# A change to a kernel

A Trainium2 kernel in raw Bass. Each change is traced through the code before it is run; then its result is given, and at the end why.

## The inputs

From the reference program:

~~~python
kernel_name = 'mk_cond_seq_d2_seqx_r8_4e9589'
~~~

The reference program's inputs, by name, type and shape:

~~~text
x: float32 [16, 128, 144]
cond_1152: float32 [16, 144]
L0_cond_w_adaln: float32 [144, 864]
L0_cond_b_adaln: float32 [864]
L0_cond_w_qkv: float32 [144, 432]
L0_cond_b_qkv: float32 [432]
L0_cond_w_proj: float32 [144, 144]
L0_cond_b_proj: float32 [144]
L0_cond_w_gate: float32 [144, 4]
L0_cond_w1: float32 [4, 144, 576]
L0_cond_b1: float32 [4, 576]
L0_cond_w2: float32 [4, 576, 144]
L0_cond_b2: float32 [4, 144]
L1_cond_ln1_w: float32 [144]
L1_cond_ln1_b: float32 [144]
L1_cond_wq: float32 [144, 144]
L1_cond_wk: float32 [144, 144]
L1_cond_wv: float32 [144, 144]
L1_cond_wo: float32 [144, 144]
L1_cond_wo_b: float32 [144]
L1_cond_ln2_w: float32 [144]
L1_cond_ln2_b: float32 [144]
L1_cond_fc1_w: float32 [144, 576]
L1_cond_fc1_b: float32 [576]
L1_cond_fc2_w: float32 [576, 144]
L1_cond_fc2_b: float32 [144]
L1_cond_ada_w: float32 [144, 864]
L1_cond_ada_b: float32 [864]
~~~

## The kernel

This version passes the check below. Parts that the changes do not touch are left out, as marked.

~~~python
from contextlib import ExitStack
import concourse.bass as bass
from concourse import mybir
ALU = mybir.AluOpType
ACT = mybir.ActivationFunctionType
AX = mybir.AxisListType
F32 = mybir.dt.float32
F32R = mybir.dt.float32r
BF16 = mybir.dt.bfloat16
P = 128
BATCH, SEQ, C = 16, 128, 144
HEADS, HD = 16, 9
EXPERTS, HID = 4, 576
SCALE = HD ** -0.5
EPS = (1e-6, 1e-5)
CM = P
CR = C - CM
SLOT = 32
NS = P // SLOT
G = 4
NG = BATCH // G
GT = G * SEQ
PAIRS = 2
HP = HEADS // PAIRS
HB = HP // 2
LEAD = 4
RING = 5
NP = PAIRS * BATCH
GP = PAIRS * G
OW = HD + 1
PARTS = 3
SROWS = PARTS * PARTS * HD
MROWS = SROWS + 2
CT = HD * HEADS
ROWS8 = 8 * HEADS
VW = 32
MT0 = EXPERTS * HID // P
MT1 = 5
MSET = (0, 1, 3, 4)
def build(nc, x, cond, w_adaln, b_adaln, w_qkv, b_qkv, w_proj, b_proj, w_gate, w1, b1, w2, b2,
          ln1_w, ln1_b, wq, wk, wv, wo, wo_b, ln2_w, ln2_b, fc1_w, fc1_b, fc2_w, fc2_b,
          ada_w, ada_b, out):
    qk_dram = nc.dram_tensor("qk_scratch", [2 * NG, 2, G, PARTS, CT, SEQ], BF16).ap()
    gate_dram = nc.dram_tensor("gate_scratch", [2, 2, BATCH, C], F32).ap()
    with ExitStack() as ctx:
        def sb(name, shape, dt=F32):
            return ctx.enter_context(nc.sbuf_tensor(name, shape, dt))
        def sem(name):
            return ctx.enter_context(nc.semaphore(name))
        s_pair = ctx.enter_context(nc.psum_tensor("s_pair", [P, 1024], F32))
        st_pair = ctx.enter_context(nc.psum_tensor("st_pair", [P, 1024], F32))
        bank = [s_pair[:, 0:512], s_pair[:, 512:1024], st_pair[:, 0:512], st_pair[:, 512:1024]]
        bank += [ctx.enter_context(nc.psum_tensor(f"bank{i}", [P, 512], F32))[:, :] for i in range(4, 8)]
        O_BANK, PREP, SMALL = (4, 5), bank[6], bank[7]
        REST_BANK = {0: bank[3], 1: bank[1], 3 * NG + 1: bank[1], 3 * NG + 2: bank[1], 3 * NG + 3: bank[1]}
        HALF = 3 * C
        MOD_BANK = (bank[0][:, 0:P], PREP[:, 0:P])
        MODT_BANK = ((bank[1], bank[4]), (bank[2], SMALL))
        QK_BANK = ((PREP, bank[1], bank[2]), (PREP, bank[4], bank[5]), (PREP,) * 3, (PREP,) * 3,
                   (PREP, bank[1], bank[2]), (PREP, bank[2], bank[3]), (PREP,) * 3, (PREP,) * 3)
        V_BANK = ((bank[3], SMALL),) + ((PREP, PREP),) * 3 + ((PREP, bank[3]),) + ((PREP, PREP),) * 3
        DOWN_BANK = bank[4], bank[5], SMALL
        xs = sb("xs", [P, BATCH * C])
        ident = sb("ident", [P, P])
        identb = sb("identb", [P, P], BF16)
        stats = sb("stats", [P, G, 6])
        msum, mdif, sq2, mean, vdif, vown = [sb(n, [P, G]) for n in
                                             "msum mdif sq2 mean vdif vown".split()]
        rstd = sb("rstd", [P, G])
        var_eps = sb("var_eps", [P, G])
        minus_half = sb("minus_half", [P, G])
        xn = sb("xn", [P, G, CM])
        xr = sb("xr", [P, G, NS, SLOT])
        h32 = sb("h32", [P, GT])
        hhi = sb("hhi", [P, GT], F32R)
        hlo = sb("hlo", [P, GT], F32R)
        r32 = sb("r32", [P, GT])
        hR = sb("hR", [P, GT], F32R)
        a_main = sb("a_main", [P, 4, BATCH])
        b_main = sb("b_main", [P, 4, BATCH])
        a_rest = sb("a_rest", [P, 4, BATCH])
        b_rest = sb("b_rest", [P, 4, BATCH])
        mask = sb("mask", [P, 2])
        low_slots = sb("low_slots", [P, 1])
        lnm = sb("lnm", [P, 4])
        lnr = sb("lnr", [P, 4])
        c_nat = sb("c_nat", [BATCH, C + 1])
        cT = sb("cT", [P, BATCH])
        cTr = sb("cTr", [CR + 1, BATCH])
        mod_sb = sb("mod_sb", [BATCH, 2, HALF])
        c_tmp = mod_sb[:, 0, :]
        g_att = sb("g_att", [P, G, C])
        g_mlp = sb("g_mlp", [P, G, C])
        sq = [sb(f"sq{l}", [P, 3 * C]) for l in range(2)]
        sqr = [sb(f"sqr{l}", [P, 3 * C]) for l in range(2)]
        bw = sb("bw", [P, EXPERTS, C])
        wqk_hi = [sb(f"wqk_hi{l}", [P, 2 * C], F32R) for l in range(2)]
        wqk_lo = [sb(f"wqk_lo{l}", [P, 2 * C], F32R) for l in range(2)]
        wqk_r = [sb(f"wqk_r{l}", [P, 2 * C], F32R) for l in range(2)]
        wv_r = [sb(f"wv_r{l}", [P, C], F32R) for l in range(2)]
        wo_m = [sb(f"wo_m{l}", [P, C]) for l in range(2)]
        wo_r = [sb(f"wo_r{l}", [P, C]) for l in range(2)]
        N0, N1 = EXPERTS * HID, HID
        w1_hi = sb("w1_hi", [P, N0], F32R)
        w1_lo = sb("w1_lo", [P, N0], F32R)
        w1_r = sb("w1_r", [P, N0], F32R)
        f1_hi = sb("f1_hi", [P, N1], F32R)
        f1_lo = sb("f1_lo", [P, N1], F32R)
# ... lines 109 to 113 left out
        wg_r = sb("wg_r", [P, EXPERTS], F32R)
        w2_sb = sb("w2_sb", [P, EXPERTS * MT1, C])
        f2_sb = sb("f2_sb", [P, MT1, C])
        b2_sb = sb("b2_sb", [P, EXPERTS, C])
        hid = sb("hid", [P, MT0 * GT])
        hid4 = sb("hid4", [P, GT])
        NA = 6 * C
        ada_m = [hid[:, (2 * l) * NA:(2 * l + 1) * NA] for l in range(2)]
        ada_r = [hid[0:CR + 1, (2 * l + 1) * NA:(2 * l + 2) * NA] for l in range(2)]
        o = 4 * NA
        s1 = hid[:, o:o + N0]
        s1r = hid[:, o + N0:o + 2 * N0]
        o += 2 * N0
        sf = hid[:, o:o + N1]
        sfr = hid[:, o + N1:o + 2 * N1]
        parts = sb("parts", [P, 3, G, PARTS, SEQ], BF16)
        resid = sb("resid", [P, GT])
        QA = sb("QA", [P, G, HEADS, SEQ], BF16)
        KA = sb("KA", [P, G, HEADS, SEQ], BF16)
        HQ = HEADS * SEQ // 2
        fifth = [hid[:, i * HQ:(i + 1) * HQ].bitcast(BF16).rearrange("p (h t) -> p h t", h=HEADS)
                 for i in range(2)]
        QAs = [QA[:, j, :, :] for j in range(G)] + [fifth[0]]
        KAs = [KA[:, j, :, :] for j in range(G)] + [fifth[1]]
        V = sb("V", [P, 2 * G, HEADS, OW])
# ... lines 139 to 146 left out
        first_resid = (resid, osb, pr[:, 1, 0:GT])
        later_resid = (resid, hid[:, 2 * HQ:2 * HQ + GT], hid[:, 2 * HQ + GT:2 * HQ + 2 * GT])
        rinv = sb("rinv", [P, HEADS])
        an = sb("an", [P, 2 * P])
# ... lines 151 to 167 left out
        names = """rest_zero ld_x0 ld_x ld_c ld_ada0 ld_ada1 ld_ln ld_qkv0 ld_qkv1 ld_wo ld_s1 ld_w1 ld_f1 ld_w2
# ... lines 169 to 172 left out
            proj_mm att_t x_att g_att_ld0 g_att_ld1 g_mlp_ld gate_x cw_b mix_s mod_read
            gl_mm gl_c lg_T gate_s gate_e cw_s b2_s w1_mm gelu w2_mm acc_s acc_g x_mlp
            f1_mm f1_gelu f2_mm f2_t st_out""".split()
        s = {n: sem(n) for n in names}
        qk_ld = [sem(f"qk_ld{j}") for j in range(RING)]
        half_ld = [sem(f"half_ld{h}") for h in range(PAIRS)]
        def need(eng, name, value):
            if isinstance(value, int) and value <= 0:
                return
            eng.wait_ge(s[name], value)
        def xt(t):
            return xs[:, t * C:(t + 1) * C]
        def prep_order(L, p):
            a0 = NG * L
# ... lines 187 to 268 left out
            if p in (NP - 3, NP - 1):
                late.append(("UP_PE", (L, 0, (p - NP + 3) // 2)))
            return pre, first, mid, late, post
        def attention_step(L, p):
            B0, P0 = BATCH * L, NP * L
# ... lines 274 to 311 left out
        UP_EARLY = 5
        def prologue(L):
            if L == 1:
                return
            yield "STATS", 1
            for t in range(PARTS):
# ... lines 318 to 362 left out
        def mlp_order(L, g):
# ... lines 364 to 367 left out
            if g > 0:
                yield "G_MLP", NG * L + g
            tiles = MT0 if L == 0 else MT1
            for m in range(tiles):
                if L == 0 and m == 4:
# ... lines 373 to 405 left out
            if L == 1:
                between = {0: [("APPLY", (n + 2, (0, 1)))] if ahead else [],
                           1: [("SPLIT_R", n + 1)] if more else [],
                           2: [("APPLY", (n + 2, (2, 3)))] if ahead else []}
            elif g < NG - 2:
                between = {0: [("STATS", n + 2)], 2: [("MOMENTS", n + 2)], 4: [("APPLY", (n + 2, (0, 1)))],
                           6: [("APPLY", (n + 2, (2, 3)))]}
            elif g == NG - 2:
                between = {0: [("QK", (a, t)) for t in range(3)]
                           + [("PART_R", (a, 0)), ("PART_B", (a, 0)), ("STORE", (a, 0))],
# ... lines 416 to 431 left out
        def program():
            for L in range(2):
                yield from prologue(L)
                for p in range(-LEAD if L == 0 else 0, NP):
                    yield from attention_step(L, p)
                yield from attention_end(L)
                for g in range(NG):
                    yield from mlp_order(L, g)
        def rows(t):
            return P if t > 0 else 2 * HEADS
        def by_batch(tile, n):
            return tile[0:n, :].rearrange("c (j t) -> c j t", j=G)
        def resid_of(a, t):
            return (first_resid if a % NG < 2 else later_resid)[t]
        def slot_of(B):
            return B % BATCH % RING
        def uses_of_slot(B):
            in_layer = (BATCH - 1 - slot_of(B)) // RING + 1
            return B // BATCH * in_layer + B % BATCH // RING + (0 if slot_of(B) == 0 else 1)
        def max_landed(B):
            if B % BATCH == 0:
                return "m_first", 16 * (B // BATCH + 1)
            return "m_ld", 16 * (B - B // BATCH)
        def last_in_slot(B):
            b = B % BATCH
            if b >= RING:
                return B - RING
            return -1 if B < BATCH else max(n for n in range(BATCH) if n % RING == b)
        def phase(n):
            if n in (2 * NG - 1, 2 * NG):
                return (2, 0) if n == 2 * NG - 1 else (1, NG - 1)
            return n // NG, n % NG
        def place(ph, g):
            n = NG * ph + g
            return 4 * NG - 1 - n if n in (2 * NG - 1, 2 * NG) else n
        def values_before(n):
            ph, g = phase(n)
            if ph % 2 == 0:
                return 2 * (NG * (ph // 2) + g)
            return 2 * NG * (ph // 2 + 1) + (2 if n == 2 * NG else 0)
        def need_inputs_used(eng, n):
            ph, g = phase(n - 1)
            need(eng, "v_mm", values_before(n))
            if n > 0 and ph % 2:
                need(eng, *(("w1_mm", MT0 * (g + 1)) if ph == 1 else ("f1_mm", MT1 * (g + 1))))
        def split_by_pool(n):
            ph, g = phase(n)
            return ph % 2 == 0 and g > 1
        def piece(k):
            return slice(k * HID, (k + 1) * HID)
        WPIECES = 10
        NADA = 16 * 3
        QK_LOADS = 16 * (1 + PARTS)
        NW2 = 16 * (2 * EXPERTS + 4)
        NLN = 16 * (4 + 4 * NS)
        NQKV = (16 * (1 + 2 * NS), 16 * (3 + 3 * NS))
        block = ctx.enter_context(nc.Block())
        @block.sync
        def _(sp):
# ... lines 491 to 494 left out
            def load_ada(L, w, b):
                done = s[f"ld_ada{L}"]
                sp.dma_start(ada_m[L], w[0:CM, :]).then_inc(done, 16)
                sp.dma_start(ada_r[L][0:CR, :], w[CM:C, :]).then_inc(done, 16)
                sp.dma_start(ada_r[L][CR:CR + 1, :], b.unsqueeze(0)).then_inc(done, 16)
# ... lines 500 to 531 left out
            def late_loads():
                for i, v in enumerate((ln1_w, ln1_b, ln2_w, ln2_b)):
# ... lines 534 to 538 left out
                    if odd:
                        sp.dma_start(w2_sb[half:P, m, :], w2[i, 0:half, :]).then_inc(s["ld_w2"], 16)
                    else:
                        sp.dma_start(w2_sb[0:half, m + 4, :], w2[i, 4 * P:HID, :]).then_inc(s["ld_w2"], 16)
                    yield
                    sp.dma_start(lnm[:, i:i + 1], v[0:CM].unsqueeze(1)).then_inc(s["ld_ln"], 16)
# ... lines 545 to 566 left out
            def store_parts(a, t):
                sp.wait_ge(s["part_c"], 3 * a + t + 1)
                if t > 0:
                    sp.dma_start(qk_dram[a, t - 1, 0, :, 0:ROWS8, :].rearrange("p c t -> c p t"),
                                 parts[0:ROWS8, t, 0, :, :]).then_inc(s["scr_w"], 16)
                    return
                for which in range(2):
                    sp.dma_start(qk_dram[a, which, :, :, ROWS8:CT, :].rearrange("j p c t -> c (j p) t"),
                                 parts[which * HEADS:(which + 1) * HEADS, t, :, :, :]
                                 .rearrange("c j p t -> c (j p) t")).then_inc(s["scr_w"], 16)
            def store_rest(a, t):
                sp.wait_ge(s["part_c"], 3 * a + t + 1)
                sp.dma_start(qk_dram[a, t - 1, 1:, :, 0:ROWS8, :].rearrange("j p c t -> c (j p) t"),
                             parts[0:ROWS8, t, 1:, :, :].rearrange("c j p t -> c (j p) t")
                             ).then_inc(s["scr_rest"], 16)
# ... lines 582 to 606 left out
            def load_half(h):
                need(sp, "scr_w", 64)
                rows3, heads = PARTS * HD, slice(HP * h, HP * (h + 1))
                sp.dma_start(QAs[0][0:SROWS, heads, :],
                             qk_dram[0, 0, 0].rearrange("p (d h) t -> (p d) h t", h=HEADS)[:, heads, :]
                             .rearrange("r h t -> r (h t)").unsqueeze(1)
                             .to_broadcast([rows3, PARTS, HP * SEQ])).then_inc(half_ld[h], 16)
                for p in range(PARTS):
                    r = p * rows3
                    sp.dma_start(KAs[0][r:r + rows3, heads, :].rearrange("p h t -> p (h t)"),
                                 qk_dram[0, 1, 0].rearrange("b (d h) t -> d b h t", h=HEADS)[:, :, heads, :]
                                 .rearrange("d b h t -> d b (h t)")).then_inc(half_ld[h], 16)
            def store_max(B):
                sp.wait_ge(s["mt_c"], B + 1)
                sp.dma_start(QAs[slot_of(B)][SROWS:MROWS, :, :], mT[:, :]).then_inc(s["m_ld"], 16)
            def load_gate_att(a, half):
                L, t = a // NG, G * (a % NG) + 2 * half
                need(sp, "x_att", G * (a - 1) + 2 * half + 2)
                if a % NG == 0 and half == 0:
                    sp.wait_ge(s["gate_st"], 16 * (L + 1))
                sp.dma_start(g_att[:, 2 * half:2 * half + 2, :],
                             gate_dram[L, 0, t:t + 2, :].partition_broadcast(P)).then_inc(s[f"g_att_ld{half}"], 16)
            def load_gate_mlp(m):
                L, t = m // NG, G * (m % NG)
                need(sp, "x_mlp", G * m)
                sp.dma_start(g_mlp[:, :, :],
                             gate_dram[L, 1, t:t + G, :].partition_broadcast(P)).then_inc(s["g_mlp_ld"], 16)
            def store_gates(L):
                sp.wait_ge(s["gate_c"], 2 * L + 2)
                sp.dma_start(gate_dram[L].rearrange("w b c -> b w c"),
                             mod_sb[:, :, 2 * C:]).then_inc(s["gate_st"], 16)
            def store_out(g):
                for t, n in ((G * g, G),) if g < NG - 1 else ((G * g, G - 1), (BATCH - 1, 1)):
                    sp.wait_ge(s["x_mlp"], BATCH + t + n)
                    sp.dma_start(out.rearrange("b p c -> p b c")[:, t:t + n, :],
                                 xs[:, t * C:(t + n) * C].rearrange("p (b c) -> p b c", c=C)).then_inc(s["st_out"], 16)
# ... lines 643 to 667 left out
        def _(pool):
# ... lines 669 to 684 left out
            def inverse_deviation(n):
                pool.wait_ge(s["aggr_s"], n + 1)
                gp.tensor_tensor(rstd[:, :], var_eps[:, :], minus_half[:, :],
                                 ALU.pow).then_inc(s["rstd_s"], 1)
            def main_split(n):
                pool.wait_ge(s["h_hi"], n + 1)
                gp.tensor_tensor(hlo[:, :], h32[:, :], hhi[:, :].bitcast(F32), ALU.subtract).then_inc(s["h_lo"], 1)
                pool.wait_ge(s["h_lo"], n + 1)
            def rest_split(n):
                pool.wait_ge(s["r_hi"], n + 1)
                half = slice(2 * SLOT, P)
                gp.tensor_tensor(hR[half, :], r32[half, :], hR[half, :].bitcast(F32),
                                 ALU.subtract).then_inc(s["h_ready"], 1)
                pool.wait_ge(s["h_ready"], n + 1)
            def part_c(a, t):
                n = rows(t)
                pool.wait_ge(s["part_b"], 3 * a + t + 1)
                gp.tensor_tensor(parts[0:n, t, :, 2, :], by_batch(resid_of(a, t), n), parts[0:n, t, :, 1, :],
                                 ALU.subtract).then_inc(s["part_c"], 1)
                pool.wait_ge(s["part_c"], 3 * a + t + 1)
            def max_split(B):
                pool.wait_ge(s["max_s"], PAIRS * (B + 1))
                need(pool, "mt_mm", B)
                gp.tensor_copy(mp[:, 0, :], mx[:, :]).then_inc(s["msplit"], 1)
                pool.wait_ge(s["msplit"], 2 * B + 1)
                gp.tensor_tensor(mp[:, 1, :], mx[:, :], mp[:, 0, :], ALU.subtract).then_inc(s["msplit"], 1)
                pool.wait_ge(s["msplit"], 2 * B + 2)
            def residual_sum(B):
                t = B % BATCH
                pool.wait_ge(s["att_t"], B + 1)
                need(pool, "x_mlp", B // BATCH * BATCH)
                gp.tensor_tensor(xt(t), xt(t), tmp[:, :], ALU.add).then_inc(s["x_att"], 1)
                pool.wait_ge(s["x_att"], B + 1)
            def expert_bias(g):
                if g == 0:
                    pool.wait_ge(s["ld_w2"], NW2)
                for j in range(G):
# ... lines 722 to 732 left out
                    pool.wait_ge(s["b2_s"], 3 * t + 2)
                    need(pool, "acc_s", 4 * (t - G) + 1)
                    gp.tensor_tensor(bias4[:, j, :], bw2[:, 0, :], bw2[:, 1, :],
                                     ALU.add).then_inc(s["b2_s"], 1)
# ... lines 737 to 739 left out
            gp.memset(beat[:, :, :, :], 0.0)
            gp.memset(w2_sb[:, MT1 - 1:MT1 + 1, :], 0.0)
            gp.memset(w2_sb[:, 3 * MT1 - 1:3 * MT1 + 1, :], 0.0)
            gp.memset(mp_pad[:, :], 0.0)
            gp.memset(an[:, CM:2 * P], 0.0).then_inc(s["padded"], 1)
# ... lines 745 to 763 left out
        def _(act):
            sc = nc.scalar
            def h_main(n):
                ph, g = phase(n)
                need(act, "v_mm", values_before(n))
                need(act, "h_ready", n)
                if g == 0:
                    act.wait_ge(s["mod_read"], ph + 1)
                need(act, "T_done", 2 * n + 1)
                for j in range(G):
                    t = G * g + j
                    last = sc.activation(h32[:, j * SEQ:(j + 1) * SEQ], PREP[:, j * SEQ:(j + 1) * SEQ],
                                         ACT.Identity, bias=b_main[:, ph, t:t + 1], scale=a_main[:, ph, t:t + 1])
                last.then_inc(s["h_main"], 1)
            def h_rest(n):
                ph, g = phase(n)
                need(act, "T_done", 2 * n + 2)
                src = REST_BANK.get(n, PREP)
                for j in range(G):
                    t = G * g + j
                    last = sc.activation(r32[:, j * SEQ:(j + 1) * SEQ], src[:, j * SEQ:(j + 1) * SEQ],
                                         ACT.Identity, bias=b_rest[:, ph, t:t + 1], scale=a_rest[:, ph, t:t + 1])
                last.then_inc(s["h_rest"], 1)
            def h_round(n):
                need_inputs_used(act, n)
                act.wait_ge(s["h_main"], n + 1)
                sc.copy(hhi[:, :], h32[:, :]).then_inc(s["h_hi"], 1)
            def rest_round(n):
                act.wait_ge(s["h_rest"], n + 1)
                sc.copy(hR[:, :], r32[:, :]).then_inc(s["r_hi"], 1)
            def part_a(a, t, src):
                n = rows(t)
                if t < 2:
                    need(act, *(("scr_w", 64 * a) if t == 0 else ("scr_rest", 32 * a)))
                act.wait_ge(s["qk_mm"], 3 * a + t + 1)
                sc.copy(parts[0:n, t, :, 0, :], by_batch(src, n)).then_inc(s["part_a"], 1)
            def part_b(a, t):
                n = rows(t)
                act.wait_ge(s["part_r"], 3 * a + t + 1)
                sc.copy(parts[0:n, t, :, 1, :], by_batch(resid_of(a, t), n)).then_inc(s["part_b"], 1)
            def v_out(a, k, src):
                act.wait_ge(s["v_mm"], 2 * a + k + 1)
                if a == 0 and k == 0:
                    act.wait_ge(s["pooled"], 4)
                need(act, "pv_mm", GP * (a - 2) + PAIRS * 2 * (k + 1))
                b = G * (a % 2) + 2 * k
                sc.copy(V[:, b:b + 2, :, 0:HD].rearrange("p j h d -> p (j h) d"),
                        src[:, 0:2 * C].rearrange("p (h d) -> p h d", d=HD)).then_inc(s["v_ready"], 1)
            def m_out(B):
                act.wait_ge(s["mt_mm"], B + 1)
                need(act, *max_landed(B - 1))
                sc.copy(mT[:, :], SMALL[0:2 * HEADS, 0:SEQ // 2].bitcast(BF16)).then_inc(s["mt_c"], 1)
            def store_first_max(B):
                act.wait_ge(s["mt_c"], B + 1)
                sc.dma_start(QAs[slot_of(B)][SROWS:MROWS, :, :], mT[:, :]).then_inc(s["m_first"], 16)
            def exp_pair(Pn):
                act.wait_ge(s["st_mm"], Pn + 1)
                need(act, "pv_mm", Pn - 1)
                if Pn == NP:
                    act.wait_ge(s["acc_s"], 4 * BATCH)
                if Pn % NP == 1:
                    act.wait_ge(s["part_c"], 3 * NG * (Pn // NP) + 6)
                sc.activation(pr[:, Pn % 2, :], st_pair[:, :], ACT.Exp, scale=SCALE).then_inc(s["exp_s"], 1)
            def o_out(B):
                need(act, "pv_mm", PAIRS * (B + 1))
                need(act, "o_T", B)
                if B % BATCH == 0:
                    act.wait_ge(s["part_c"], 3 * NG * (B // BATCH) + 6)
                sc.copy(osb[:, :], bank[O_BANK[B % 2]][:, :]).then_inc(s["o_ev"], 1)
            def a_out(B):
                o_bank = bank[O_BANK[B % 2]]
                need(act, "a_T", B + 1)
                need(act, "proj_mm", B)
                sc.copy(aT[:, :], o_bank[:, 0:2 * SEQ]).then_inc(s["a_c"], 1)
            def mod_out(L, half):
                act.wait_ge(s["mod_mm"], 2 * L + half + 1)
                need(act, "gate_st", 16 * L)
                sc.copy(mod_sb[:, half, :], MODT_BANK[L][half][0:BATCH, 0:HALF]).then_inc(s["gate_c"], 1)
            def round_weights(k):
                if k == 0:
# ... lines 844 to 846 left out
                if k < 4:
                    last = sc.copy(w1_hi[:, piece(k)], s1[:, piece(k)])
                elif k < 8:
                    last = sc.copy(w1_r[:, piece(k - 4)], s1r[:, piece(k - 4)])
                elif k == 8:
                    act.wait_ge(s["ld_f1"], 16 * (1 + 2 * NS))
                    sc.copy(f1_hi[:, :], sf)
# ... lines 854 to 858 left out
            def gelu(L, g, m):
                if L == 0:
# ... lines 861 to 865 left out
                    act.wait_ge(s["w1_mm"], MT0 * g + m + 1)
                    sc.activation(hid[:, m * GT:(m + 1) * GT], bank[m % 4][:, :],
                                  ACT.Gelu_apprx_tanh).then_inc(s["gelu"], 1)
                    return
                if m == 0:
                    need(act, "w2_mm", 8 * NG)
                    need(act, "f2_mm", G * g)
                act.wait_ge(s["f1_mm"], MT1 * g + m + 1)
                n = P if m < 4 else HID - 4 * P
                dst = hid[:, m * GT:(m + 1) * GT] if m < 4 else hid4[0:n, :]
                sc.activation(dst, bank[m % 4][0:n, :], ACT.Gelu).then_inc(s["f1_gelu"], 1)
            def logits_out(g):
                act.wait_ge(s["gl_mm"], g + 1)
                need(act, "lg_T", g)
                sc.copy(lgT[:, :], SMALL[0:EXPERTS, :]).then_inc(s["gl_c"], 1)
            act.wait_ge(s["ld_c"], 16)
            sc.activation(c_tmp[:, C:2 * C], c_nat[:, 0:C], ACT.Exp, scale=-1.0).then_inc(s["silu"], 1)
            act.wait_ge(s["zeroed"], 1)
            for dst in (s1r, sfr):
                for c in range(0, dst.shape[1], 3 * C):
                    n = min(3 * C, dst.shape[1] - c)
                    last = sc.copy(dst[:, c:c + n], sqr[1][:, 0:n])
            last.then_inc(s["rest_zero"], 1)
            act.wait_ge(s["cond_T"], 1)
# ... lines 890 to 933 left out
        def _(dve):
            v = nc.vector
            done = [0]
            def step(ins):
                done[0] += 1
                ins.then_inc(s["mod_done"], 1)
                dve.wait_ge(s["mod_done"], done[0])
            def weights(L):
                dve.wait_ge(s["ld_qkv%d" % L], NQKV[L])
                need(dve, "part_c", 3 * NG * L)
                need(dve, "o_T", BATCH * L)
                for src, dst in ((sq[L], wp32), (sqr[L], wr32)):
                    sv = src[:, 0:2 * C].rearrange("p (w h d) -> p w d h", w=2, d=HD)
                    for w in range(2):
                        v.tensor_copy(dst[:, w * ROWS8:(w + 1) * ROWS8].rearrange("p (d h) -> p d h", d=8),
                                      sv[:, w, 0:8, :])
                    last = v.tensor_copy(dst[:, 2 * ROWS8:2 * C].rearrange("p (w h) -> p w h", w=2),
                                         sv[:, :, 8, :])
                step(last)
# ... lines 953 to 958 left out
            def value_weights(L):
                step(v.tensor_copy(wv_r[L][:, :], sqr[L][:, 2 * C:3 * C]))
                v.scalar_tensor_tensor(wv_r[L][:, :], wv_r[L][:, :].bitcast(F32), low_slots[:, 0:1],
                                       sqr[L][:, 2 * C:3 * C], ALU.mult,
                                       ALU.add).then_inc(s["v_weights"], 1)
                dve.wait_ge(s["v_weights"], L + 1)
            def first_rest(n):
                dve.wait_ge(s["T_done"], 2 * n + 2)
                need(dve, "h_ready", n)
                src = REST_BANK[n]
                for j in range(G):
                    t = G * n + j
                    last = v.tensor_scalar(r32[:, j * SEQ:(j + 1) * SEQ], src[:, j * SEQ:(j + 1) * SEQ],
                                           a_rest[:, 0, t:t + 1], b_rest[:, 0, t:t + 1], ALU.mult, ALU.add)
                last.then_inc(s["h_rest"], 1)
            def first_part_c(a, t):
                dve.wait_ge(s["part_b"], 3 * a + t + 1)
                dve.wait_ge(s["part_c"], 3 * a + t)
                v.tensor_tensor(parts[:, t, :, 2, :], by_batch(resid_of(a, t), P), parts[:, t, :, 1, :],
                                ALU.subtract).then_inc(s["part_c"], 1)
# ... lines 979 to 996 left out
            def split_weights(k):
                if k < 4:
                    dve.wait_ge(s["wsplit"], k + 1)
                    last = v.tensor_tensor(w1_lo[:, piece(k)], s1[:, piece(k)], w1_hi[:, piece(k)].bitcast(F32),
                                           ALU.subtract)
                elif k < 8:
                    dve.wait_ge(s["wsplit"], k + 1)
                    rest = w1_r[:, piece(k - 4)]
                    last = v.scalar_tensor_tensor(rest, rest.bitcast(F32), low_slots[:, 0:1],
                                                  s1r[:, piece(k - 4)], ALU.mult, ALU.add)
                elif k == 8:
                    dve.wait_ge(s["wsplit"], 9)
                    v.tensor_tensor(wg_lo[:, :], sg[:, :], wg_hi[:, :].bitcast(F32), ALU.subtract)
# ... lines 1010 to 1017 left out
            def batch_stats(n):
                ph, g = phase(n)
                if ph == 0:
                    dve.wait_ge(s["ld_x0" if g == 0 else "ld_x"], 16)
                elif ph == 2:
                    need(dve, "x_mlp", G * g + G)
                else:
                    need(dve, "x_att", BATCH * (ph // 2) + G * g + G)
                need(dve, "sums_s", n)
                for j in range(G):
                    last = v.bn_stats(stats[:, j, :], xt(G * g + j))
                last.then_inc(s["stats_s"], 1)
# ... lines 1030 to 1057 left out
            def main_split(n):
                dve.wait_ge(s["h_hi"], n + 1)
                v.tensor_tensor(hlo[:, :], h32[:, :], hhi[:, :].bitcast(F32), ALU.subtract).then_inc(s["h_lo"], 1)
            def rest_split(n):
                dve.wait_ge(s["r_hi"], n + 1)
                half = slice(2 * SLOT, P)
                v.tensor_tensor(hR[half, :], r32[half, :], hR[half, :].bitcast(F32),
                                ALU.subtract).then_inc(s["h_ready"], 1)
            def part_r(a, t, src):
                n = rows(t)
                dve.wait_ge(s["part_a"], 3 * a + t + 1)
                if a % NG == 0 and t > 0:
                    need(dve, *(("o_T", BATCH * (a // NG)) if t == 1 else ("pv_mm", NP * (a // NG))))
                else:
                    need(dve, "part_c", 3 * (a - 1) + t + 1)
                v.tensor_tensor(by_batch(resid_of(a, t), n), by_batch(src, n), parts[0:n, t, :, 0, :],
                                ALU.subtract).then_inc(s["part_r"], 1)
            def row_max(Pn):
                B, h = Pn // PAIRS, Pn % PAIRS
                dve.wait_ge(s["s_mm"], Pn + 1)
                if h == 0:
                    need(dve, "msplit", 2 * B)
                src = st_pair if Pn in (1, 3) else s_pair
                v.tensor_reduce(mx[:, HP * h:HP * (h + 1)], src[:, :].rearrange("p (h k) -> p h k", k=SEQ),
                                AX.X, ALU.max).then_inc(s["max_s"], 1)
            def normalise(B):
                o_bank = bank[O_BANK[B % 2]]
                need(dve, "o_T", B + 1)
                ov = o_bank[:, :].rearrange("p (h w) -> p h w", w=SLOT)
                v.reciprocal(rinv[:, :], ov[:, :, HD]).then_inc(s["rinv_s"], 1)
                dve.wait_ge(s["rinv_s"], B + 1)
                need(dve, "a_T", B)
                v.tensor_tensor(an[:, 0:C].rearrange("p (h d) -> p h d", d=HD), ov[:, :, 0:HD],
                                rinv[:, :].unsqueeze(2).to_broadcast([P, HEADS, HD]),
                                ALU.mult).then_inc(s["an_s"], 1)
                dve.wait_ge(s["an_s"], B + 1)
            def attention_residual(B):
                a, j = B // G, B % G
                dve.wait_ge(s["proj_mm"], B + 1)
                need(dve, "x_att", B)
                if j % 2 == 0:
                    need(dve, f"g_att_ld{j // 2}", 16 * (a + 1))
                v.tensor_tensor(tmp[:, :], bank[O_BANK[B % 2]][:, 0:C], g_att[:, j, :],
                                ALU.mult).then_inc(s["att_t"], 1)
            def gating(g):
                n = 4 * g
                need(dve, "lg_T", g + 1)
                need(dve, "cw_b", g)
                v.tensor_copy(lg[:, :, :].rearrange("p j e -> p (j e)"),
                              SMALL[:, 0:G * EXPERTS]).then_inc(s["gate_s"], 1)
                dve.wait_ge(s["gate_s"], n + 1)
                v.tensor_reduce(lmax[:, :], lg[:, :, :], AX.X, ALU.max)
                for e in range(EXPERTS):
                    for lo, hi, op in ((0, e, ALU.is_gt), (e + 1, EXPERTS, ALU.is_ge)):
                        if lo < hi:
                            last = v.tensor_tensor(beat[:, e, :, lo:hi],
                                                   lg[:, :, e:e + 1].to_broadcast([P, G, hi - lo]),
                                                   lg[:, :, lo:hi], op)
                last.then_inc(s["gate_s"], 1)
                dve.wait_ge(s["gate_s"], n + 2)
                v.tensor_tensor(dl[:, :, :], lg[:, :, :],
                                lmax[:, :].unsqueeze(2).to_broadcast([P, G, EXPERTS]),
                                ALU.subtract).then_inc(s["gate_e"], 1)
                v.tensor_reduce(cnt[:, :, :], beat[:, :, :, :].rearrange("p b j e -> p j e b"),
                                AX.X, ALU.add).then_inc(s["gate_s"], 1)
                dve.wait_ge(s["gate_s"], n + 3)
                v.tensor_scalar(sel[:, :, :], cnt[:, :, :], 1.5, None, ALU.is_lt).then_inc(s["gate_s"], 1)
                dve.wait_ge(s["gate_s"], n + 4)
            def mixing(g):
                dve.wait_ge(s["gate_x"], g + 1)
                v.tensor_tensor(es[:, :, :], ex[:, :, :], sel[:, :, :], ALU.mult).then_inc(s["cw_b"], 1)
                dve.wait_ge(s["cw_b"], g + 1)
                v.tensor_reduce(den[:, :], es[:, :, :], AX.X, ALU.add).then_inc(s["mix_s"], 1)
                dve.wait_ge(s["mix_s"], 2 * g + 1)
                v.reciprocal(rden[:, :], den[:, :]).then_inc(s["mix_s"], 1)
                dve.wait_ge(s["mix_s"], 2 * g + 2)
                need(dve, "b2_s", 12 * g)
                v.tensor_tensor(cw[:, :, :], es[:, :, :],
                                rden[:, :].unsqueeze(2).to_broadcast([P, G, EXPERTS]),
                                ALU.mult).then_inc(s["cw_s"], 1)
            def experts_residual(g, j, pair):
                t = G * g + j
                if j == 0 and pair == 0:
                    dve.wait_ge(s["cw_s"], g + 1)
                    need(dve, "g_mlp_ld", 16 * (g + 1))
                if pair == 0:
                    dve.wait_ge(s["b2_s"], 3 * t + 3)
                for e in (2 * pair, 2 * pair + 1):
                    if e % 2 == 0:
                        dve.wait_ge(s["w2_mm"], 2 * t + e // 2 + 1)
                    need(dve, "acc_s", 4 * t + e)
                    src = bank[O_BANK[e // 2]][:, (e % 2) * C:(e % 2 + 1) * C]
                    v.scalar_tensor_tensor(acc[:, :], src, cw[:, j, e:e + 1],
                                           bias4[:, j, :] if e == 0 else acc[:, :],
                                           ALU.mult, ALU.add).then_inc(s["acc_s"], 1)
                if pair == 0:
                    return
                dve.wait_ge(s["acc_s"], 4 * t + 4)
                if t == 0:
                    dve.wait_ge(s["x_att"], BATCH)
                v.tensor_tensor(tmp[:, :], acc[:, :], g_mlp[:, j, :], ALU.mult).then_inc(s["acc_g"], 1)
                dve.wait_ge(s["acc_g"], t + 1)
                v.tensor_tensor(xt(t), xt(t), tmp[:, :], ALU.add).then_inc(s["x_mlp"], 1)
            def mlp_residual(g, j):
                t = G * g + j
                if j == 0:
                    need(dve, "g_mlp_ld", 16 * (NG + g + 1))
                need(dve, *(("x_att", 2 * BATCH) if isinstance(t, int) and t == 0
                            else ("x_mlp", BATCH + t)))
                dve.wait_ge(s["f2_mm"], t + 1)
                v.tensor_tensor(tmp[:, :], DOWN_BANK[t % 3][:, 0:C], g_mlp[:, j, :],
                                ALU.mult).then_inc(s["f2_t"], 1)
                dve.wait_ge(s["f2_t"], t + 1)
                v.tensor_tensor(xt(t), xt(t), tmp[:, :], ALU.add).then_inc(s["x_mlp"], 1)
            def setup():
                v.memset(sqr[0][:, :], 0.0)
                v.memset(wo_r[0][:, :], 0.0)
                v.memset(wo_r[1][:, :], 0.0)
                v.memset(sqr[1][:, :], 0.0).then_inc(s["zeroed"], 1)
                v.memset(c_nat[:, C:C + 1], 1.0)
                v.memset(hid4[64:65, :], 1.0)
                for i in O_BANK:
                    v.memset(bank[i], 0.0)
                v.memset(low_slots[:, :], 0.0)
                step(v.memset(mask[:, :], 0.0))
                for k in range(NS):
                    if k % 2:
                        v.memset(low_slots[SLOT * k:SLOT * (k + 1), :], -1.0)
                    v.memset(mask[SLOT * k:SLOT * k + CR, 0:1], 1.0)
                    v.memset(mask[SLOT * k:SLOT * k + CR + 1, 1:2], 1.0)
                dve.wait_ge(s["silu"], 1)
                step(v.tensor_scalar(c_tmp[:, 0:C], c_tmp[:, C:2 * C], 1.0, None, ALU.add))
                step(v.reciprocal(c_tmp[:, 2 * C:3 * C], c_tmp[:, 0:C]))
                v.tensor_tensor(c_nat[:, 0:C], c_nat[:, 0:C], c_tmp[:, 2 * C:3 * C],
                                ALU.mult).then_inc(s["silu"], 1)
                batch_stats(0)
                moments(0)
# ... lines 1195 to 1244 left out
        def _(pe):
            te = nc.tensor
            def transposes(n, rest):
                if rest and n == 1:
                    pe.wait_ge(s["part_r"], 2)
                elif rest and n in REST_BANK:
                    need(pe, "f1_gelu", MT1 * (n - 3 * NG - 1) + 2 if n > 0 else 0)
                elif rest:
                    need(pe, "h_main", n + 1)
                else:
# ... lines 1255 to 1258 left out
                    need(pe, "normed", 4 * (n + 1))
                dst = REST_BANK.get(n, PREP) if rest else PREP
                for j in range(G):
                    src = xr[:, j, :, :].rearrange("p s c -> p (s c)") if rest else xn[:, j, :]
                    last = te.transpose(dst[:, j * SEQ:(j + 1) * SEQ], src, ident[:, :])
                last.then_inc(s["T_done"], 1)
            def product(dst, hi, lo, rest, cols, first_of=None):
                if first_of is not None:
                    pe.wait_ge(s["h_hi"], first_of + 1)
                te.matmul(dst, lo[:, cols], hhi[:, :], start=True, stop=False)
                te.matmul(dst, hi[:, cols], hhi[:, :], start=False, stop=False)
                if first_of is not None:
                    pe.wait_ge(s["h_lo"], first_of + 1)
                te.matmul(dst, hi[:, cols], hlo[:, :], start=False, stop=False)
                if first_of is not None:
                    pe.wait_ge(s["h_ready"], first_of + 1)
                return te.matmul(dst, rest[:, cols], hR[:, :], start=False, stop=True)
            def qk(a, t):
                L, dst = a // NG, QK_BANK[a][t]
                if t == 0:
                    pe.wait_ge(s["qk_weights"], L + 1)
# ... lines 1280 to 1284 left out
                if a % NG > 1:
                    need(pe, "part_r", 3 * a + t)
                cols = slice((t - 1) * ROWS8, t * ROWS8) if t > 0 else slice(2 * ROWS8, 2 * C)
                product(dst[0:rows(t), :], wqk_hi[L], wqk_lo[L], wqk_r[L], cols,
                        place(2 * L, a % NG) if t == 0 else None).then_inc(s["qk_mm"], 1)
            def values(a, k):
                L, dst = a // NG, V_BANK[a][k]
                need(pe, "part_r", 3 * a + (1 if a % NG < 2 else 3))
                if k == 0:
# ... lines 1294 to 1296 left out
                for c in range(2):
                    j = 2 * k + c
                    tok = slice(j * SEQ, (j + 1) * SEQ)
                    te.matmul(dst[:, c * C:(c + 1) * C], h32[:, tok], sq[L][:, 2 * C:3 * C], start=True, stop=False)
                    last = te.matmul(dst[:, c * C:(c + 1) * C], hR[:, tok], wv_r[L][:, :], start=False, stop=True)
                last.then_inc(s["v_mm"], 1)
            def scores(Pn):
# ... lines 1304 to 1312 left out
                if B == 0:
                    pe.wait_ge(half_ld[h], QK_LOADS)
                elif h == 0:
                    pe.wait_ge(qk_ld[k], QK_LOADS * uses_of_slot(B))
                dst = st_pair if Pn in (1, 3) else s_pair
                if Pn == 1:
                    pe.wait_ge(s["gate_c"], 3)
                    pe.wait_ge(s["v_ready"], 2)
                for i in range(HP):
                    last = te.matmul(dst[:, i * SEQ:(i + 1) * SEQ],
                                     QAs[k][0:SROWS, HP * h + i, :], KAs[k][0:SROWS, HP * h + i, :],
                                     start=True, stop=True)
                last.then_inc(s["s_mm"], 1)
            def scores_T(Pn):
# ... lines 1327 to 1341 left out
                for i in range(HP):
                    last = te.matmul(st_pair[:, i * SEQ:(i + 1) * SEQ],
                                     KAs[k][0:MROWS, HP * h + i, :], QAs[k][0:MROWS, HP * h + i, :],
                                     start=True, stop=True)
                last.then_inc(s["st_mm"], 1)
            def weigh(Pn):
# ... lines 1348 to 1350 left out
                if h == 0:
                    need(pe, "att_t", B - 1)
                    if B == BATCH:
                        pe.wait_ge(s["acc_s"], 4 * BATCH)
                    pe.wait_ge(s["v_ready"], 2 * a + j // 2 + 1)
                    if B % BATCH == 0:
                        need(pe, "part_r", 3 * a + 6)
                for i in range(HP):
                    c, q = i % NS, PAIRS * h + i // NS
                    last = te.matmul(bank[O_BANK[B % 2]][SLOT * c:SLOT * c + OW, q * SEQ:(q + 1) * SEQ],
                                     V[:, G * (a % 2) + j, HP * h + i, :], pr[:, Pn % 2, i * SEQ:(i + 1) * SEQ],
                                     start=True, stop=True)
                last.then_inc(s["pv_mm"], 1)
            def out_T(B):
                o_bank = bank[O_BANK[B % 2]]
                pe.wait_ge(s["o_ev"], B + 1)
                for q in range(4):
                    last = te.transpose(o_bank[:, q * SEQ:(q + 1) * SEQ], osb[:, q * SEQ:(q + 1) * SEQ],
                                        ident[:, :])
                last.then_inc(s["o_T"], 1)
            def max_T(B):
                pe.wait_ge(s["msplit"], 2 * B + 2)
                need(pe, "mt_c", B)
                if B % BATCH == 0:
                    need(pe, *(("gate_c", 4) if B == 0 else ("gate_s", 4 * NG)))
                te.transpose(SMALL[:, 0:SEQ // 2].bitcast(BF16), mp_pad[:, :],
                             identb[:, :]).then_inc(s["mt_mm"], 1)
            def att_T(B):
                o_bank = bank[O_BANK[B % 2]]
                pe.wait_ge(s["an_s"], B + 1)
                te.transpose(o_bank[:, 0:SEQ], an[:, 0:CM], ident[:, :])
                te.transpose(o_bank[:, SEQ:2 * SEQ], an[:, CM:2 * P], ident[:, :]).then_inc(s["a_T"], 1)
            def project(B):
                L, o_bank = B // BATCH, bank[O_BANK[B % 2]]
                if B == 0:
                    need(pe, "ld_wo", 16 * 6)
                pe.wait_ge(s["a_c"], B + 1)
                te.matmul(o_bank[:, 0:C], aT[:, SEQ:2 * SEQ], wo_r[L][:, :], start=True, stop=False)
                te.matmul(o_bank[:, 0:C], aT[:, 0:SEQ], wo_m[L][:, :], start=False,
                          stop=True).then_inc(s["proj_mm"], 1)
            def modulation(L, half):
                if half == 0:
                    pe.wait_ge(s[f"ld_ada{L}"], NADA)
                if L == 1:
                    need(pe, *(("part_r", 3) if half == 0 else ("v_ready", 2)))
                dst, cols = MODT_BANK[L][half][0:BATCH, 0:HALF], slice(half * HALF, (half + 1) * HALF)
                te.matmul(dst, cT[:, :], ada_m[L][:, cols], start=True, stop=False)
                te.matmul(dst, cTr[:, :], ada_r[L][:, cols], start=False, stop=True).then_inc(s["mod_mm"], 1)
            def modulation_T(L, half):
                pe.wait_ge(s["gate_c"], 2 * L + half + 1)
                if L == 1:
                    pe.wait_ge(s["h_rest"], NG + 1)
                bk, eye = MOD_BANK[L], ident[0:BATCH, 0:BATCH]
                for i in (2 * half, 2 * half + 1):
                    at = MSET[i] % 3 * C
                    te.transpose(bk[:, 16 * i:16 * i + 16], mod_sb[:, half, at:at + CM], eye)
                    rest = mod_sb[:, half, at + CM:at + CM + SLOT]
                    for n in range(NS):
                        last = te.matmul(bk[SLOT * n:SLOT * (n + 1), 64 + 16 * i:80 + 16 * i], rest, eye,
                                         start=True, stop=True)
                last.then_inc(s["mod_T"], 1)
            def setup():
                pe.wait_ge(s["pooled"], 2)
                pe.wait_ge(s["silu"], 2)
                te.transpose(SMALL[:, 0:BATCH], c_nat[:, 0:CM], ident[0:BATCH, 0:BATCH])
                te.transpose(SMALL[0:CR + 1, BATCH:2 * BATCH], c_nat[:, CM:C + 1],
                             ident[0:BATCH, 0:BATCH]).then_inc(s["cond_T"], 1)
                pe.wait_ge(s["cond_c"], 1)
                modulation(0, 0)
                modulation_T(0, 0)
                transposes(0, False)
                transposes(0, True)
                modulation(0, 1)
            def up(L, g, m):
                count, done, tiles = ("w1_mm", "gelu", MT0) if L == 0 else ("f1_mm", "f1_gelu", MT1)
                if m == 0:
                    if L == 0 and g == NG - 1:
                        pe.wait_ge(s["part_r"], 3 * NG + 3)
                        pe.wait_ge(s["v_ready"], 2 * NG + 2)
                    need(pe, "split_s", WPIECES)
                    need(pe, "max_s", NP * (L + 1))
                if m == 2:
                    need(pe, "exp_s", NP * (L + 1))
                need(pe, done, tiles * g + (m - 3 if m >= 4 else 0))
                n = P if L == 0 or m < 4 else HID - 4 * P
                hi, lo, rest = (w1_hi, w1_lo, w1_r) if L == 0 else (f1_hi, f1_lo, f1_r)
                last = product(bank[m % 4][0:n, :], hi, lo, rest, slice(m * P, m * P + n),
                               place(2 * L + 1, g) if m == 0 else None)
                last.then_inc(s[count], 1)
            def logits(g):
                need(pe, "mt_c", BATCH)
                need(pe, "gate_s", 4 * g)
                product(SMALL[0:EXPERTS, :], wg_hi, wg_lo, wg_r, slice(0, EXPERTS)).then_inc(s["gl_mm"], 1)
            def logits_T(g):
                pe.wait_ge(s["gl_c"], g + 1)
                for j in range(G):
                    last = te.transpose(SMALL[:, j * EXPERTS:(j + 1) * EXPERTS],
                                        lgT[:, j * SEQ:(j + 1) * SEQ], ident[0:EXPERTS, 0:EXPERTS])
                last.then_inc(s["lg_T"], 1)
            def down_experts(g, j, pair):
                t = G * g + j
                if t == 0 and pair == 0:
                    pe.wait_ge(s["ld_w2"], NW2)
                    need(pe, "att_t", BATCH)
                tok = slice(j * SEQ, (j + 1) * SEQ)
                if j == 0:
                    need(pe, "gelu", MT0 * g + MT0 // 2 * (pair + 1))
                need(pe, "acc_s", 4 * t - 2 + 2 * pair)
                for e in (2 * pair, 2 * pair + 1):
                    dst = bank[O_BANK[pair]][:, (e % 2) * C:(e % 2 + 1) * C]
                    for i in range(MT1):
                        at = (e * HID // P + i) * GT + j * SEQ
                        last = te.matmul(dst, hid[:, at:at + SEQ], w2_sb[:, MT1 * e + i, :],
                                         start=(i == 0), stop=(i == MT1 - 1))
                last.then_inc(s["w2_mm"], 1)
            def down(g, j):
                t = G * g + j
                if t == 0:
                    need(pe, "att_t", 2 * BATCH)
                if j == 0:
                    need(pe, "f1_gelu", MT1 * (g + 1))
                need(pe, "f2_t", t - 2)
                if t == 2:
                    need(pe, "mt_c", 2 * BATCH)
                dst = DOWN_BANK[t % 3][:, 0:C]
                for m in range(MT1):
                    n = P if m < 4 else HID - 4 * P + 1
                    src = hid[:, m * GT + j * SEQ:m * GT + (j + 1) * SEQ] if m < 4 \
                        else hid4[0:n, j * SEQ:(j + 1) * SEQ]
                    last = te.matmul(dst, src, f2_sb[0:n, m, :], start=(m == 0), stop=(m == MT1 - 1))
                last.then_inc(s["f2_mm"], 1)
            setup()
            for what, i in program():
                if what == "H_MAIN":
                    transposes(i, False)
                if what == "H_REST":
                    transposes(i, True)
                if what == "QK":
                    qk(*i)
                if what == "V":
                    values(*i)
                if what == "MAX":
                    scores(i)
                if what == "MAX_T":
                    max_T(i)
                if what == "SCORE":
                    scores_T(i)
                if what == "PV":
                    weigh(i)
                if what == "OUT_T":
                    out_T(i)
                if what == "ATT_T":
                    att_T(i)
                if what == "PROJ":
                    project(i)
                if what == "MOD":
                    modulation(*i)
                if what == "MODT":
# ... lines 1509 to 1521 left out
_INS = ["x", "cond_1152",
# ... lines 1523 to 1527 left out
def kernel(**inputs):
# ... lines 1529 to 1533 left out
    for name in _INS:
        a = np.ascontiguousarray(inputs[name])
        arrays[f"in_{name}"] = a
        args.append(nc.dram_tensor(f"in_{name}", a.shape, mybir.dt.from_np(a.dtype),
                                   kind="ExternalInput").ap())
    out = nc.dram_tensor("out", (BATCH, SEQ, C), F32, kind="ExternalOutput").ap()
    build(nc, *args, out)
    return run_bass_kernel_spmd(nc, [arrays], core_ids=[0]).results[0]["out"]
~~~

## The check

Each version is built for the chip and then run in the instruction-level simulator with its race detector on. The run must end, and the outputs must be finite and agree with the reference within bounds. A version can fail by a data race, a semaphore race, a deadlock, NaN or inf, wrong values, a read of memory that it has not written, or a refusal by the build. The simulator fills memory that was never written with NaN and refuses most reads of bytes that still belong to an earlier tile.

## Change 1, to the kernel above

~~~diff
--- before.py
+++ after.py
@@ -60,6 +60,10 @@
                    (PREP, bank[1], bank[2]), (PREP, bank[2], bank[3]), (PREP,) * 3, (PREP,) * 3)
         V_BANK = ((bank[3], SMALL),) + ((PREP, PREP),) * 3 + ((PREP, bank[3]),) + ((PREP, PREP),) * 3
         DOWN_BANK = bank[4], bank[5], SMALL
+        def expert_out(t, e):
+            if t < BATCH - G:
+                return DOWN_BANK[(EXPERTS * t + e) % 3][:, 0:C]
+            return bank[O_BANK[e // 2]][:, (e % 2) * C:(e % 2 + 1) * C]
         xs = sb("xs", [P, BATCH * C])
         ident = sb("ident", [P, P])
         identb = sb("identb", [P, P], BF16)
@@ -1146,7 +1150,7 @@
                     if e % 2 == 0:
                         dve.wait_ge(s["w2_mm"], 2 * t + e // 2 + 1)
                     need(dve, "acc_s", 4 * t + e)
-                    src = bank[O_BANK[e // 2]][:, (e % 2) * C:(e % 2 + 1) * C]
+                    src = expert_out(t, e)
                     v.scalar_tensor_tensor(acc[:, :], src, cw[:, j, e:e + 1],
                                            bias4[:, j, :] if e == 0 else acc[:, :],
                                            ALU.mult, ALU.add).then_inc(s["acc_s"], 1)
@@ -1440,6 +1444,7 @@
             def logits(g):
                 need(pe, "mt_c", BATCH)
                 need(pe, "gate_s", 4 * g)
+                need(pe, "acc_s", EXPERTS * G * g)
                 product(SMALL[0:EXPERTS, :], wg_hi, wg_lo, wg_r, slice(0, EXPERTS)).then_inc(s["gl_mm"], 1)
             def logits_T(g):
                 pe.wait_ge(s["gl_c"], g + 1)
@@ -1455,12 +1460,18 @@
                 tok = slice(j * SEQ, (j + 1) * SEQ)
                 if j == 0:
                     need(pe, "gelu", MT0 * g + MT0 // 2 * (pair + 1))
-                need(pe, "acc_s", 4 * t - 2 + 2 * pair)
+                if t >= BATCH - G:
+                    need(pe, "acc_s", 4 * t - 2 + 2 * pair)
+                elif j == 0:
+                    pe.wait_ge(s["gate_s"], 4 * g + 1)
                 for e in (2 * pair, 2 * pair + 1):
-                    dst = bank[O_BANK[pair]][:, (e % 2) * C:(e % 2 + 1) * C]
+                    if t < BATCH - G:
+                        need(pe, "acc_s", EXPERTS * t + e - 2)
                     for i in range(MT1):
                         at = (e * HID // P + i) * GT + j * SEQ
-                        last = te.matmul(dst, hid[:, at:at + SEQ], w2_sb[:, MT1 * e + i, :],
+                        half = t < BATCH - G and i == (MT1 - 1 if e % 2 == 0 else 0)
+                        k = slice(e % 2 * (P // 2), (e % 2 + 1) * (P // 2)) if half else slice(0, P)
+                        last = te.matmul(expert_out(t, e), hid[k, at:at + SEQ], w2_sb[k, MT1 * e + i, :],
                                          start=(i == 0), stop=(i == MT1 - 1))
                 last.then_inc(s["w2_mm"], 1)
             def down(g, j):
~~~

### Trace

1. Hunks in order.
 - New `expert_out(t, e)`: for t < 12 it gives columns 0:144 of `DOWN_BANK[(4t+e)%3]` (bank 4, bank 5, or SMALL = bank 7). For t = 12..15 it gives the old slice of bank 4 or 5.
 - `experts_residual`: `src` becomes `expert_out(t, e)` (VectorE read).
 - `logits(g)`: adds a wait `acc_s >= 16g` before the write of SMALL.
 - `down_experts`: the old `acc_s` wait stays only for t >= 12. For t < 12, j == 0 waits `gate_s >= 4g+1`, and each expert waits `acc_s >= 4t+e-2`. The boundary tile of each expert uses 64 rows, 0:64 for even e (i = 4) and 64:128 for odd e (i = 0). The destination is `expert_out`.

2. Names. `expert_out` is defined in `build` after `DOWN_BANK`, `O_BANK` and `bank`, and before the engine bodies. `t = G*g+j` is already used as a list index in `mlp_residual` (`DOWN_BANK[t % 3]`), so it is a Python integer there, and it comes from the same unrolled `program()` here. `half` and `k` are local to `down_experts`. Both the writer and the reader call the same function with the same t and e, so addresses agree.

3. Does the rotation protect a bank from being overwritten before VectorE reads it? Let n = 4t+e.
 - `acc_s` rises once per n, in order, because each step first does `need(dve, "acc_s", 4 * t + e)`.
 - n = 0 to bank 4, n = 1 to bank 5, n = 2 to SMALL: the waits are -2, -1 and 0, so skipped.
 - n = 3 goes to bank 4 and waits 1: read 0 is done. n = 4 goes to bank 5 and waits 2: read 1 is done.
 - Middle: n = 22 goes to bank 5 and waits 20, so reads 0..19 are done; the previous user is n = 19.
 - Last: n = 47 goes to SMALL and waits 45, so read 44 is done; the previous user is n = 44.
 The wait is exactly n-3 completed, the earlier user of that bank.

4. Handover to the old layout at t = 12. Pair 0 writes bank 4 and waits `acc_s >= 46`; bank 4 was last used by n = 45. Pair 1 writes bank 5 and waits 48; its last rotating user was n = 46. Both are covered, and `logits(3)` has already waited 48.

5. Start of the phase. Banks 4 and 5 were last read in attention by `attention_residual`. At t = 0, pair 0, `need(pe, "att_t", BATCH)` covers both banks. This matters more now because n = 1 goes to bank 5 in pair 0 rather than pair 1, but the count 16 includes B = 15, the last reader of bank 5.

6. SMALL shared with the gate. The sequence for group g is: `logits` writes, ScalarE copies to `lgT` (`gl_c`), `logits_T` writes after `gl_c >= g+1`, and VectorE copies SMALL to `lg` and makes the first `gate_s` increment, number 4g+1. Could n = 2 of the group land before that copy? `elif j == 0: pe.wait_ge(s["gate_s"], 4 * g + 1)` stands before both pairs' matmuls of j = 0. Earlier groups supply exactly 4g (`gate_s` n+1 to n+4 with n = 4g), so 4g+1 can be met only by this group's copy. In the other direction, `logits(g)` waits 16g, every accumulation of groups below g. For g = 1 that is 16, for g = 3 it is 48.

7. Other users of SMALL. `m_out` reads finish at `mt_c` 16, which `logits` waits on before any down projection. `max_T(16)` waits `gate_s` 16, and by then every rotating read was over (48 before `logits(3)`). The second modulation's SMALL use is demanded by `scores(1)` through `gate_c >= 3` and by `max_T(0)` through `gate_c` 4, so it lies early in attention. `V_BANK` names SMALL only for a = 0. No unsynchronised user of bank 7 appears.

8. Boundary tiles. 576 = 4.5 × 128. For e = 0, `e*HID//P` = 0 and i runs over tiles 0..4; tile 4's first 64 rows belong to it. For e = 1 the base is 4, and tile 4 rows 64:128 are its first hidden units. e = 2 has base 9, ending in tile 13 rows 0:64. e = 3 has base 13, starting at rows 64:128. The printed loads agree: odd fills `w2_sb[half:P, m, :]` from `w2[i, 0:half]`, even fills `w2_sb[0:half, m + 4, :]` from `w2[i, 4*P:HID]`, and 64 rows are left in both cases. The dropped rows were zeroed by `gp.memset(w2_sb[:, MT1 - 1:MT1 + 1, :], 0.0)` and `gp.memset(w2_sb[:, 3 * MT1 - 1:3 * MT1 + 1, :], 0.0)`, so the sum is unchanged. Both operands start at partition 64 or 0, which are allowed row positions.

9. Do the half tiles collide in PSUM? The Trainium skill says matmuls on different row tiles may run together, and that two such writes of one tiling mode into one bank × quadrant raise an error. The e-even tail uses rows 0:64 and the following e-odd head uses rows 64:128; these can overlap. Their destinations are n%3 and (n+1)%3, different banks. In the old layout they would share a bank, but `half` is false for t >= 12. Within one expert, the half tile neighbours a full 128-row matmul that needs the same rows. The odd expert ends on a full tile, so the next even head is full against full. No disjoint row pair of neighbouring experts meets in one bank, and n-3, the bank's previous user, is already read when n starts (step 3).

10. Accumulation bits. Each expert starts with `start=True` in its own bank, and the odd head writes all 128 output partitions although it contracts 64 rows. The later matmuls therefore add to its output. The increment of `w2_mm` is on the last matmul of the pair; matmuls complete in program order, so the even bank is finished too when VectorE passes `2*t + e//2 + 1`.

11. Is there a wait cycle? The second expert of a pair at n+1 needs accumulation n-2, the first of the preceding pair. That accumulation needs `w2_mm` of the preceding pair, already issued earlier on TensorE. So the pair of waits alone has no cycle. The old wait needed only n-3 and earlier at that point, so TensorE runs one accumulation less ahead. A cycle would need VectorE to do work, before that accumulation, that depends on TensorE work placed after the current pair (for example a QK and PART_R placed between). The ordering lines of `mlp_order` (373 to 405 and 416 to 431) are left out and settle it.

12. The same for `logits(g)`: it needs all accumulations of g-1. The printed `if L == 0 and m == 4:` lies in the up-projection loop of group g, and `program()` runs `mlp_order` group by group, so the down projections of g-1 would normally precede it. The early `UP_PE` entries printed are for group 0, where the wait is 0. For `gate_s >= 4g+1`, the gate copy depends on `logits_T`; the down projection's pair 0 already waits on nine gelu tiles, past m = 4. The exact place of `logits_T` is not printed. No printed line closes a cycle.

13. Operand legality. `scalar_tensor_tensor` still reads a single PSUM tensor, and 144 fp32 columns are 576 bytes, inside a bank. There is no new SBUF or PSUM allocation.

14. Weighing. Bank reuse, the gate's bank, the half tiles and the handover close with exact counts. The riskiest new access is the TensorE write of expert results into SMALL, closed by the wait on `gate_s` 4g+1 ahead and `acc_s` 16g behind. What remains is a deadlock through unseen ordering, possible but unsupported by printed lines. The forecast is a pass.

Verdict before the run: it passes the check (chance of passing: 77 in 100).

### Result

The version passed the check. It also gave the right result on a Trainium2 chip.

## Why change 1 passed

A near version failed with a data race:

~~~text
PsumBankConflict: PSUM bank conflict (core 0): DVE READ(bank4) and the earlier PE WRITE(bank4) both use PSUM bank 4, partitions 0-31, and nothing orders them: the earlier instruction is PE instruction #1184 and engine DVE is only synchronized with PE instructions through #1180.
Prior Instruction I-5433 :  PE Matmult out=[dt.float32@bank4_set+256:[[512, 128], [1, 144]]] in=[dt.float32@w2_sb_set+1872:[[2880, 128], [1, 144]], dt.float32@hid_set+6144:[[9216, 128], [1, 128]]] start_tensor_calc=False stop_tensor_calc=False tile_size=(128, 128) tile_position=(0, 0) 
[cut]
~~~

From that version to this one (the hunks that bear on the fault; one other is left out):

~~~diff
--- before.py
+++ after.py
@@ -61,4 +61,8 @@
         V_BANK = ((bank[3], SMALL),) + ((PREP, PREP),) * 3 + ((PREP, bank[3]),) + ((PREP, PREP),) * 3
         DOWN_BANK = bank[4], bank[5], SMALL
+        def expert_out(t, e):
+            if t < BATCH - G:
+                return DOWN_BANK[(EXPERTS * t + e) % 3][:, 0:C]
+            return bank[O_BANK[e // 2]][:, (e % 2) * C:(e % 2 + 1) * C]
         xs = sb("xs", [P, BATCH * C])
         ident = sb("ident", [P, P])
@@ -1147,5 +1151,5 @@
                         dve.wait_ge(s["w2_mm"], 2 * t + e // 2 + 1)
                     need(dve, "acc_s", 4 * t + e)
-                    src = bank[O_BANK[e % 2]][:, pair * (P + P):pair * (P + P) + C]
+                    src = expert_out(t, e)
                     v.scalar_tensor_tensor(acc[:, :], src, cw[:, j, e:e + 1],
                                            bias4[:, j, :] if e == 0 else acc[:, :],
@@ -1456,12 +1461,16 @@
                 if j == 0:
                     need(pe, "gelu", MT0 * g + MT0 // 2 * (pair + 1))
-                need(pe, "acc_s", 4 * t - 2 + 2 * pair)
+                if t >= BATCH - G:
+                    need(pe, "acc_s", 4 * t - 2 + 2 * pair)
+                elif j == 0:
+                    pe.wait_ge(s["gate_s"], 4 * g + 1)
                 for e in (2 * pair, 2 * pair + 1):
-                    dst = bank[O_BANK[e % 2]][:, pair * (P + P):pair * (P + P) + C]
+                    if t < BATCH - G:
+                        need(pe, "acc_s", EXPERTS * t + e - 2)
                     for i in range(MT1):
                         at = (e * HID // P + i) * GT + j * SEQ
-                        shared = MT1 - 1 if e % 2 == 0 else 0
-                        k = slice(0, P) if i != shared else slice(e % 2 * (P // 2), (e % 2 + 1) * (P // 2))
-                        last = te.matmul(dst, hid[k, at:at + SEQ], w2_sb[k, MT1 * e + i, :],
+                        half = t < BATCH - G and i == (MT1 - 1 if e % 2 == 0 else 0)
+                        k = slice(e % 2 * (P // 2), (e % 2 + 1) * (P // 2)) if half else slice(0, P)
+                        last = te.matmul(expert_out(t, e), hid[k, at:at + SEQ], w2_sb[k, MT1 * e + i, :],
                                          start=(i == 0), stop=(i == MT1 - 1))
                 last.then_inc(s["w2_mm"], 1)
~~~

The easiest break is TensorE overwriting a bank that VectorE is still reading. With n = 4t + e, `expert_out` rotates over three banks, and `need(pe, "acc_s", EXPERTS * t + e - 2)` requires reads 0 to n-3 done; n-3 is the bank's previous user.

The near version put each expert in `bank[O_BANK[e % 2]]`, so experts 0 and 2 shared bank 4 at columns 0 and 256. It kept `need(pe, "acc_s", 4 * t - 2 + 2 * pair)`, which for pair 1 gives only 4t, while the read of expert 0 makes `acc_s` 4t + 1. The message fits: `w2_sb_set+1872` is 13 × 144, and `hid_set+6144` is 12 × 512, so PE #1184 is expert 2, i = 3, j = 0. That is the fourth matmul of its expert, and #1180 likely ends pair 0. The DVE read is likely expert 0's.

The same wait was safe in the passing kernel because `bank[O_BANK[pair]]` sent pair 1 to bank 5. Disjoint columns do not help: the PSUM page makes the bank × quadrant the unit of conflict, and the message applies it.

The trace in hindsight. Step 3 decided it: the wait for n leaves exactly n-3 read, the bank's previous user. Step 4 closed the return to the old layout with 46 and 48, and step 9 closed the half tiles. One clause of step 7 is false: `gate_c` 3 is reached by `mod_out(1, 0)`, which reads bank 2, so the wait in `scores(1)` does not cover SMALL; only `gate_c` 4, awaited by `max_T(0)`, covers the half in SMALL, and the step's conclusion stands on that. Steps 11 and 12 left a wait cycle open because the lines of `mlp_order` are not printed; the pass, in the simulator and on the chip, settles that this version does not deadlock.

To carry over. When matmul outputs are reassigned among PSUM banks, recount for each write the last read of that whole bank, not of those columns, and check that the semaphore value waited for includes it.
